# A change to a kernel

A Trainium2 kernel in Tile. Each change is traced through the code before it is run; then its result is given, and at the end why.

## The inputs

From the reference program:

~~~python
kernel_name = 'mk_prb_d1_jaxref_r8_c9dc63'
_drawn_inputs = setup_inputs
def setup_inputs(seed: int=0):
    np.random.seed(seed)
    _w = jnp.asarray
    def _L0_attn_setup():
        import jax, jax.numpy as jnp
        import numpy as np
        HEADS = 16
        SCALE = 8.0
        EPS = 1e-12
        def _l2norm(t):
            n = jnp.sqrt(jnp.sum(t * t, axis=-1, keepdims=True))
            return t / jnp.maximum(n, EPS)
        key = jax.random.key(seed)
        k0, k1, k2, k3, k4 = jax.random.split(key, 5)
        b, n, d = (1, 512, 128)
        w_scale = 1.0 / np.sqrt(d)
        return {'x': jax.random.normal(k0, (b, n, d), dtype=jnp.float32), 'Wq': jax.random.normal(k1, (d, d), dtype=jnp.float32) * w_scale, 'Wk': jax.random.normal(k2, (d, d), dtype=jnp.float32) * w_scale, 'Wv': jax.random.normal(k3, (d, d), dtype=jnp.float32) * w_scale, 'Wo': jax.random.normal(k4, (d, d), dtype=jnp.float32) * w_scale}
    _L0_attn_in = _L0_attn_setup()
    def _L0_ffn_setup():
        import jax, jax.numpy as jnp
        import numpy as np
        B, S, H, M, E, K = (4, 256, 128, 512, 8, 2)
        key = jax.random.key(seed)
        ks = jax.random.split(key, 6)
        x = jax.random.normal(ks[0], (B, S, H), dtype=jnp.float32)
        Wr = jax.random.normal(ks[1], (E, H), dtype=jnp.float32) * (1.0 / np.sqrt(H))
        W1 = jax.random.normal(ks[2], (E, M, H), dtype=jnp.float32) * np.sqrt(2.0 / (H + M))
        b1 = jax.random.normal(ks[3], (E, M), dtype=jnp.float32) * 1e-06
        W2 = jax.random.normal(ks[4], (E, H, M), dtype=jnp.float32) * np.sqrt(2.0 / (H + M))
        b2 = jax.random.normal(ks[5], (E, H), dtype=jnp.float32) * 1e-06
        return {'x': x, 'Wr': Wr, 'W1': W1, 'b1': b1, 'W2': W2, 'b2': b2}
    _L0_ffn_in = _L0_ffn_setup()
    _d = {'L0_attn_x': _L0_attn_in['x'], 'L0_attn_Wq': _L0_attn_in['Wq'], 'L0_attn_Wk': _L0_attn_in['Wk'], 'L0_attn_Wv': _L0_attn_in['Wv'], 'L0_attn_Wo': _L0_attn_in['Wo'], 'L0_ffn_Wr': _L0_ffn_in['Wr'], 'L0_ffn_W1': _L0_ffn_in['W1'], 'L0_ffn_b1': _L0_ffn_in['b1'], 'L0_ffn_W2': _L0_ffn_in['W2'], 'L0_ffn_b2': _L0_ffn_in['b2']}
    _x0 = _d['L0_attn_x']
    _d['L0_attn_x'] = jax.random.normal(jax.random.fold_in(jax.random.key(seed), 1), (16, 512, 128), dtype=_x0.dtype)
    del _x0
    return _d
def setup_inputs(seed=0):
    import zlib
    import numpy as np
    out = dict(_drawn_inputs(seed))
    spreads = {}
    factors = {}
    for name, (base, spread) in spreads.items():
        noise = np.random.default_rng([zlib.crc32(name.encode()), seed]).standard_normal(out[name].shape)
        drawn = base * np.exp(spread * noise) if base else spread * noise
        out[name] = jnp.asarray(drawn.astype(out[name].dtype))
    for name, factor in factors.items():
        out[name] = (out[name] * factor).astype(out[name].dtype)
    return out
~~~

## The kernel

This version passes the check below.

~~~python
from contextlib import ExitStack
import concourse.bass as bass
import concourse.tile as tile
from concourse import mybir
from concourse.bass import ts
from concourse.masks import make_identity
from concourse._compat import with_exitstack
F32 = mybir.dt.float32
I32 = mybir.dt.int32
AF = mybir.ActivationFunctionType
ALU = mybir.AluOpType
AX = mybir.AxisListType
PSUM = bass.MemoryType.PSUM
HEADS = 16
SCALE = 8.0
L2_EPS = 1e-12
LN_EPS = 1e-5
@with_exitstack
def attention_moe_kernel(
    ctx: ExitStack,
    tc: tile.TileContext,
    x: bass.AP,
    wq: bass.AP,
    wk: bass.AP,
    wv: bass.AP,
    wo: bass.AP,
    wrT: bass.AP,
    w1T: bass.AP,
    b1T: bass.AP,
    w2T: bass.AP,
    b2: bass.AP,
    out: bass.AP,
):
    nc = tc.nc
    B, S, D = x.shape
    E = wrT.shape[1]
    M = w1T.shape[2]
    P = 128
    NC = S // P
    NM = M // P
    DH = D // HEADS
    VW = 32
    NQKV = 3 * D
    NG = 4
    GB = 4
    LAG = 1
    T = B * S
    NT = B * NC
    BT = 2 * P
    NB = 2 * T // BT + E - 1
    NR = 3
    NFILL = -(-NB * BT // (P * NR))
    SLOTS = NFILL * P * NR
    ROW = D + 2
    FIRST = B - 3
    const = ctx.enter_context(tc.tile_pool(name="const", bufs=1))
    keep = ctx.enter_context(tc.tile_pool(name="keep", bufs=1))
    x_sb = []
    def load_x(b):
        t = keep.tile([P, NC, D], F32, tag=f"x{b}", name=f"x{b}")
        nc.sync.dma_start(t, x[b].rearrange("(c p) d -> p c d", p=P))
        x_sb.append(t)
    wall = const.tile([P, NQKV], F32, name="wall")
    wr_sb = const.tile([P, 32], F32, name="wr_sb")
    wo_sb = const.tile([P, D], F32, name="wo_sb")
    b1_sb = const.tile([P, E, NM], F32, name="b1_sb")
    nc.vector.memset(wr_sb, 0.0)
    nc.scalar.dma_start(wr_sb[:, :E], wrT)
    for n, w in enumerate((wq, wk, wv)):
        nc.scalar.dma_start(wall[:, n * D : (n + 1) * D], w)
    nc.scalar.dma_start(wo_sb, wo)
    nc.scalar.dma_start(b1_sb, b1T)
    for b in range(B):
        load_x(b)
    dram = ctx.enter_context(
        tc.tile_pool(name="dram", bufs=1, space=bass.MemoryType.DRAM)
    )
    slots = dram.tile([SLOTS, ROW], F32, name="slots")
    results = dram.tile([2 * T, D], F32, name="results")
    ident = const.tile([P, P], F32, name="ident")
    make_identity(nc, ident)
    hm4 = const.tile([P, NG, P // (NG * DH)], F32, name="hm4")
    nc.gpsimd.memset(hm4, 1.0)
    for sign, base in ((1, 0), (-1, DH - 1)):
        nc.gpsimd.affine_select(
            out=hm4,
            in_=hm4,
            compare_op=ALU.is_ge,
            fill=0.0,
            base=base,
            pattern=[[-sign * DH, NG], [-sign * NG * DH, P // (NG * DH)]],
            channel_multiplier=sign,
        )
    hmask = const.tile([P, NG], F32, name="hmask")
    nc.vector.tensor_reduce(hmask, hm4, AX.X, ALU.add)
    tri = const.tile([P, E, E], F32, name="tri")
    nc.gpsimd.memset(tri, 1.0)
    nc.gpsimd.affine_select(
        out=tri,
        in_=tri,
        compare_op=ALU.is_gt,
        fill=0.0,
        base=0,
        pattern=[[1, E], [-1, E]],
        channel_multiplier=0,
    )
    xnT = [keep.tile([P, S], F32, tag=f"xnT{b}", name=f"xnT{b}") for b in range(B)]
    wsel = keep.tile([P, 2, NT], F32, name="wsel")
    pos = keep.tile([P, 2, NT], I32, name="pos")
    bexp = keep.tile([P, NB], F32, name="bexp")
    bexp_i = keep.tile([P, NB], I32, name="bexp_i")
    bias1 = keep.tile([P, NB, NM], F32, name="bias1")
    mv = keep.tile([P, NT, 2], F32, name="mv")
    rstd = keep.tile([P, NT], F32, name="rstd")
    with ExitStack() as actx:
        actx.enter_context(
            tc.manual_schedule(engines={mybir.EngineType.PE, mybir.EngineType.SP})
        )
        pool = lambda name, bufs, **kw: actx.enter_context(
            tc.tile_pool(name=name, bufs=bufs, **kw)
        )
        p2 = pool("p2", 2)
        sm = pool("sm", 2)
        exp_p = pool("exp_p", 5)
        ps_sim = pool("ps_sim", 3, space=PSUM)
        ps_av = pool("ps_av", 1, space=PSUM)
        ps_m = pool("ps_m", 1, space=PSUM)
        def misc(name):
            return ps_m.tile([P, 512], F32, tag="misc", name=name)
        def stats(b0):
            for b in range(b0, b0 + GB):
                st = sm.tile([P, NC, 6], F32, tag="st", name=f"st{b}")
                for c in range(NC):
                    nc.vector.bn_stats(st[:, c], x_sb[b][:, c])
                    nc.vector.bn_aggr(mv[:, b * NC + c], st[:, c])
            cols = slice(b0 * NC, (b0 + GB) * NC)
            sd = sm.tile([P, GB * NC], F32, tag="sd", name=f"sd{b0}")
            nc.vector.tensor_scalar_add(sd, mv[:, cols, 1], LN_EPS)
            nc.scalar.activation(sd, sd, AF.Sqrt)
            nc.vector.reciprocal(rstd[:, cols], sd)
        vaugs = [
            p2.tile([P, NC, HEADS, VW], F32, tag=f"vaug{n}", name=f"vaug{n}", bufs=1)
            for n in range(2)
        ]
        def normalise(b):
            if b % GB == 0:
                stats(b)
            for c in range(NC):
                i = b * NC + c
                nc.gpsimd.tensor_scalar(
                    rows[:, i, :D], x_sb[b][:, c], mv[:, i, 0:1], rstd[:, i : i + 1],
                    ALU.subtract, ALU.mult,
                )
            half = ps_sim.tile([P, 2, S], F32, tag="sim", name=f"xnt{b}")
            for c in range(NC):
                nc.tensor.transpose(half[:, 0, ts(c, P)], rows[:, b * NC + c, :D], ident)
            nc.scalar.copy(xnT[b], half[:, 0])
        def route(b0):
            n = GB * NC
            cols = slice(b0 * NC, b0 * NC + n)
            lt = misc(f"lt{b0}")
            for g in range(GB):
                nc.tensor.matmul(
                    lt[32 * g : 32 * g + 32], wr_sb, xnT[b0 + g], start=True, stop=True
                )
            ltT = p2.tile([P, S], F32, tag="oa", name=f"ltT{b0}")
            nc.vector.tensor_copy(ltT, lt)
            half = ps_sim.tile([P, 2, S], F32, tag="sim", name=f"lg{b0}")
            for c in range(NC):
                nc.tensor.transpose(half[:, 0, ts(c, P)], ltT[:, ts(c, P)], ident)
            three = [P, n, E]
            def new(name, shape=three):
                return rs.tile(shape, F32, tag=name, name=f"{name}{b0}")
            lg, val, pr = new("lg"), new("val"), new("pr")
            nc.vector.tensor_copy(
                lg.rearrange("p (g c) e -> p c g e", g=GB),
                half[:, 0].rearrange("p (c g w) -> p c g w", g=GB, w=32)[:, :, :, :E],
            )
            wide = lambda t: t.unsqueeze(2).to_broadcast(three)
            tops, seen = [], lg
            for k in range(2):
                mx, at = new(f"mx{k}", [P, n]), new(f"at{k}", [P, n])
                sel = sels[k][:, cols]
                nc.vector.tensor_reduce(mx, seen, AX.X, ALU.max)
                nc.vector.tensor_tensor(val, seen, wide(mx), ALU.is_equal)
                nc.vector.tensor_mul(val, val, back_e.unsqueeze(1).to_broadcast(three))
                nc.vector.tensor_reduce(at, val, AX.X, ALU.max)
                nc.vector.tensor_tensor(sel, val, wide(at), ALU.is_equal)
                if not k:
                    nc.vector.tensor_scalar(
                        rows[:, cols, D + 1], at, -1.0, float(E), ALU.mult, ALU.add
                    )
                    rest = new("rest")
                    nc.vector.scalar_tensor_tensor(
                        rest, sel, -3.0e38, lg, ALU.mult, ALU.add
                    )
                    seen = rest
                tops.append(mx)
            nc.vector.tensor_sub(pr, lg, wide(tops[0]))
            nc.scalar.activation(pr, pr, AF.Exp)
            two = new("two", [P, 2, n])
            for k in range(2):
                nc.vector.tensor_sub(two[:, k], tops[k], tops[0])
            nc.scalar.activation(two, two, AF.Exp)
            sums = new("sums", [P, n])
            nc.vector.tensor_reduce(sums, pr, AX.X, ALU.add)
            nc.vector.reciprocal(sums, sums)
            nc.vector.tensor_mul(
                two, two, sums.unsqueeze(1).to_broadcast([P, 2, n])
            )
            nc.vector.tensor_add(sums, two[:, 0], two[:, 1])
            nc.vector.reciprocal(sums, sums)
            nc.vector.tensor_mul(
                wsel[:, :, cols], two, sums.unsqueeze(1).to_broadcast([P, 2, n])
            )
        def place():
            def wide(name, n=NT):
                t = exp_p.tile([P, 2, S], F32, tag="ex", name=name)
                return t.rearrange("p a s -> p (a s)")[:, : n * E].rearrange(
                    "p (n e) -> p n e", e=E
                )
            both = wide("both")
            nc.vector.tensor_add(both, sels[0], sels[1])
            half = ps_sim.tile([P, 2, S], F32, tag="sim", name="before")
            before, count = half[:, 0].rearrange("p (n e) -> p n e", e=E), half[:, 1]
            for e in range(E):
                nc.tensor.matmul(
                    count[:NT, e : e + 1], both[:, :, e], ones[:, 0:1],
                    start=True, stop=True,
                )
            cnt = rs.tile([NT, E], F32, tag="cnt", name="cnt")
            nc.vector.tensor_copy(cnt, count[:NT, :E])
            early = wide("early")[:NT]
            nc.vector.tensor_mul(
                early,
                cnt.unsqueeze(1).to_broadcast([NT, NT, E]),
                upper[:NT, :NT].unsqueeze(2).to_broadcast([NT, NT, E]),
            )
            nc.tensor.matmul(before, upper, both, start=True, stop=False)
            nc.tensor.matmul(before, ones[:NT], early, start=False, stop=True)
            total = misc("total")
            nc.tensor.matmul(total[:, :E], ones[:NT], cnt, start=True, stop=True)
            many = T // BT
            more = rs.tile([P, E, many], F32, tag="more", name="more")
            nblk = rs.tile([P, E], F32, tag="nblk", name="nblk")
            start = rs.tile([P, E], F32, tag="start", name="start")
            end = rs.tile([P, E], F32, tag="end", name="end")
            tot = rs.tile([P, E], F32, tag="tot", name="tot")
            nc.vector.tensor_copy(tot, total[:, :E])
            nc.vector.tensor_tensor(
                more,
                tot.unsqueeze(2).to_broadcast([P, E, many]),
                steps_bt.unsqueeze(1).to_broadcast([P, E, many]),
                ALU.is_gt,
            )
            nc.vector.tensor_reduce(nblk, more, AX.X, ALU.add)
            sq = rs.tile([P, E, E], F32, tag="sq", name="sq")
            nc.vector.tensor_mul(
                sq, tri, nblk.unsqueeze(1).to_broadcast([P, E, E])
            )
            nc.vector.tensor_reduce(start, sq, AX.X, ALU.add)
            nc.vector.tensor_add(end, start, nblk)
            nc.vector.tensor_single_scalar(start, start, float(BT), ALU.mult)
            slot = wide("slot")
            nc.vector.tensor_add(
                slot, before, start.unsqueeze(1).to_broadcast([P, NT, E])
            )
            for k in range(2):
                mine = wide(f"mine{k}")
                at = rs.tile([P, NT], F32, tag="slot_k", name=f"slot_k{k}")
                nc.vector.tensor_mul(mine, slot, sels[k])
                nc.vector.tensor_reduce(at, mine, AX.X, ALU.add)
                nc.vector.tensor_copy(pos[:, k], at)
            past = wide("past", NB)
            nc.vector.tensor_tensor(
                past,
                iota_b.unsqueeze(2).to_broadcast([P, NB, E]),
                end.unsqueeze(1).to_broadcast([P, NB, E]),
                ALU.is_ge,
            )
            nc.vector.tensor_reduce(bexp, past, AX.X, ALU.add)
            nc.vector.tensor_scalar_min(bexp, bexp, float(E - 1))
            nc.vector.tensor_copy(bexp_i, bexp)
            nc.vector.tensor_tensor(
                past,
                bexp.unsqueeze(2).to_broadcast([P, NB, E]),
                iota_b[:, :E].unsqueeze(1).to_broadcast([P, NB, E]),
                ALU.is_equal,
            )
            for m in range(NM):
                part_m = wide(f"part_m{m}", NB)
                nc.vector.tensor_mul(
                    part_m, past, b1_sb[:, :, m].unsqueeze(1).to_broadcast([P, NB, E])
                )
                nc.vector.tensor_reduce(bias1[:, :, m], part_m, AX.X, ALU.add)
        sent = []
        def send(k, i):
            sent.append(nc.gpsimd.indirect_dma_start(
                slots[:, :],
                bass.IndirectOffsetOnAxis(ap=pos[:, k, i : i + 1], axis=0),
                rows[:, i],
                None,
            ))
            apart(sent[-1], "sent")
        def apart(ins, group):
            tc.declare_no_dep(ins.ins, group=group, reason="rows of their own")
            tc.add_to_no_dep_group(group, ins.ins)
        live = {}
        def prep(b):
            st = live[b] = {}
            qkv = p2.tile([P, NC, NQKV], F32, tag="qkv", name=f"qkv{b}")
            vaug = vaugs[b % 2]
            qkn = p2.tile([P, NC, 2 * D], F32, tag="qkn", name=f"qkn{b}")
            qT = p2.tile([P, S], F32, tag="qT", name=f"qT{b}")
            kT = p2.tile([P, NG, S], F32, tag="kT", name=f"kT{b}")
            st.update(vaug=vaug, qT=qT, kT=kT)
            def proj(c):
                pp = misc(f"proj{b}_{c}")
                nc.tensor.matmul(
                    pp[:, :NQKV], xnT[b][:, ts(c, P)], wall, start=True, stop=True
                )
                nc.scalar.copy(qkv[:, c], pp[:, :NQKV])
            def l2norm():
                nc.gpsimd.tensor_copy(
                    vaug[:, :, :, 0:DH],
                    qkv[:, :, 2 * D : 3 * D].rearrange("p c (h d) -> p c h d", d=DH),
                )
                nc.gpsimd.tensor_mul(qkn, qkv[:, :, : 2 * D], qkv[:, :, : 2 * D])
                ss = sm.tile([P, NC, 2 * HEADS], F32, tag="ss", name=f"ss{b}")
                nc.vector.tensor_reduce(
                    ss, qkn.rearrange("p c (h d) -> p c h d", d=DH), AX.X, ALU.add
                )
                nc.vector.tensor_scalar_max(ss, ss, L2_EPS * L2_EPS)
                nc.scalar.activation(ss, ss, AF.Sqrt)
                rn = sm.tile([P, NC, 2 * HEADS], F32, tag="rn", name=f"rn{b}")
                nc.vector.reciprocal(rn, ss)
                nc.vector.tensor_mul(
                    qkn.rearrange("p c (h d) -> p c h d", d=DH),
                    qkv[:, :, : 2 * D].rearrange("p c (h d) -> p c h d", d=DH),
                    rn.unsqueeze(3).to_broadcast([P, NC, 2 * HEADS, DH]),
                )
            def tq():
                pt = misc(f"qt{b}")
                for c in range(NC):
                    nc.tensor.transpose(pt[:, ts(c, P)], qkn[:, c, :D], ident)
                nc.vector.tensor_copy(qT, pt)
            def tk():
                pt = misc(f"kt{b}")
                for c in range(NC):
                    nc.tensor.transpose(pt[:, ts(c, P)], qkn[:, c, D:], ident)
                nc.vector.tensor_copy(kT[:, NG - 1], pt)
                for r in range(NG):
                    nc.vector.tensor_scalar_mul(
                        kT[:, r], kT[:, NG - 1], hmask[:, r : r + 1]
                    )
            return [lambda c=c: proj(c) for c in range(NC)] + [
                l2norm, gap, gap, gap, gap, tq, tk,
            ]
        def gap():
            pass
        def part(b, r, av):
            oa = p2.tile([P, S], F32, tag="oa", name=f"oa{b}_{r}")
            nc.vector.tensor_copy(oa, av)
            def back():
                pt = misc(f"back{b}_{r}")
                for c in range(NC):
                    nc.tensor.transpose(pt[:, ts(c, P)], oa[:, ts(c, P)], ident)
                sums = pt.rearrange("p (a v) -> p a v", v=VW)
                den = sm.tile([P, NC * NG], F32, tag="den", name=f"den{b}_{r}")
                nc.vector.reciprocal(den, sums[:, :, DH])
                o = live[b]["o"].rearrange("p c (g r d) -> p (c g) r d", r=NG, d=DH)
                nc.vector.tensor_mul(
                    o[:, :, r],
                    sums[:, :, 0:DH],
                    den.unsqueeze(2).to_broadcast([P, NC * NG, DH]),
                )
            return [gap, back]
        def finish(b):
            st = live[b]
            oT = p2.tile([P, S], F32, tag="oT", name=f"oT{b}")
            def to():
                pt = misc(f"ot{b}")
                for c in range(NC):
                    nc.tensor.transpose(pt[:, ts(c, P)], st["o"][:, c], ident)
                nc.scalar.copy(oT, pt)
            def wout():
                po = misc(f"po{b}")
                for c in range(NC):
                    nc.tensor.matmul(
                        po[:, ts(c, P)], oT[:, ts(c, P)], wo_sb, start=True, stop=True
                    )
                xb = x_sb[b].rearrange("p c d -> p (c d)")
                nc.vector.tensor_add(xb, po, xb)
                del live[b]
            return [gap, to, gap, wout] + ([lambda: combine(b)] if b >= FIRST else [])
        stages = (((0, 0),), ((1, 0), (3, (NC - 1) * P)), ((2, 0),))
        def scores(b, r, stage):
            st = live[b]
            blocks = stages[stage]
            width = sum((NC - j) * P for j, _ in blocks)
            halves = [
                ps_sim.tile([P, 2, S], F32, tag="sim", name=f"sim{b}_{r}_{stage}_{n}")
                for n in range(2)
            ]
            for j, col in blocks:
                for g in range(NG):
                    rows = slice(32 * g, 32 * g + 32)
                    nc.tensor.matmul(
                        halves[g // 2][:, g % 2, col : col + (NC - j) * P],
                        st["kT"][rows, r, ts(j, P)],
                        st["qT"][rows, j * P :],
                        start=True,
                        stop=True,
                    )
            exps = []
            for n, half in enumerate(halves):
                ex = exp_p.tile([P, 2, S], F32, tag="ex", name=f"ex{b}_{r}_{stage}_{n}")
                nc.scalar.activation(
                    ex[:, :, :width], half[:, :, :width], AF.Exp, scale=SCALE
                )
                for _, col in blocks:
                    diag = ex[:, :, col : col + P]
                    nc.gpsimd.affine_select(
                        out=diag,
                        in_=diag,
                        compare_op=ALU.is_ge,
                        fill=0.0,
                        base=0,
                        pattern=[[0, 2], [1, P]],
                        channel_multiplier=-1,
                    )
                exps.append(ex)
            return exps
        def weigh(b, r, stage, ex, av):
            vaug = live[b]["vaug"]
            for j, col in stages[stage]:
                for g in range(NG):
                    nc.tensor.matmul(
                        av[32 * g : 32 * g + VW, j * P :],
                        vaug[:, j, NG * g + r],
                        ex[g // 2][:, g % 2, col : col + (NC - j) * P],
                        start=(j == 0),
                        stop=(j == 2),
                    )
        rctx = ExitStack()
        rs = rctx.enter_context(tc.tile_pool(name="rs", bufs=1))
        rows = rs.tile([P, NT, ROW], F32, name="rows")
        sels = [
            rs.tile([P, NT, E], F32, tag=f"sel{k}", name=f"sel{k}") for k in range(2)
        ]
        ones = rs.tile([P, P], F32, name="ones")
        nc.gpsimd.memset(ones, 1.0)
        upper = rs.tile([P, P], F32, name="upper")
        nc.gpsimd.affine_select(
            out=upper, in_=ones, compare_op=ALU.is_gt, fill=0.0, base=0,
            pattern=[[1, P]], channel_multiplier=-1,
        )
        count_up = rs.tile([P, NB], I32, name="count_up")
        iota_b = rs.tile([P, NB], F32, name="iota_b")
        steps_bt = rs.tile([P, T // BT], F32, name="steps_bt")
        back_e = rs.tile([P, E], F32, name="back_e")
        fill = rs.tile([P, NR, ROW], F32, name="fill")
        def counting(out, n, first, step, per_partition):
            nc.gpsimd.iota(
                count_up[:, :n], pattern=[[step, n]], base=first,
                channel_multiplier=per_partition,
            )
            nc.vector.tensor_copy(out, count_up[:, :n])
        nc.gpsimd.memset(fill, 0.0)
        nc.gpsimd.memset(fill[:, :, D : D + 1], float(2 * T))
        for k in range(NFILL):
            nc.scalar.dma_start(
                slots[k * P * NR : (k + 1) * P * NR].rearrange("(p r) w -> p r w", r=NR),
                fill,
            )
        counting(rows[:, :, D], NT, 0, 2 * P, 2)
        counting(iota_b, NB, 0, 1, 0)
        counting(steps_bt, T // BT, 0, BT, 0)
        counting(back_e, E, E, -1, 0)
        for t in vaugs:
            nc.gpsimd.memset(t, 0.0)
            nc.gpsimd.memset(t[:, :, :, DH : DH + 1], 1.0)
        for b in range(B):
            normalise(b)
            if b % GB == GB - 1:
                route(b - GB + 1)
        place()
        sends = [lambda k=k, i=i: send(k, i) for i in range(NT) for k in range(2)]
        for step in prep(0):
            step()
        pending = []
        ends, steps = [], []
        def go():
            if sends:
                sends.pop(0)()
            step = ends.pop(0) if ends else gap
            if step is gap and steps:
                step = steps.pop(0)
            step()
        def weigh_pending():
            b, r, stage, ex, av = pending.pop(0)
            weigh(b, r, stage, ex, av)
            if stage == len(stages) - 1:
                ends.extend(part(b, r, av) + (finish(b) if r == NG - 1 else []))
        def open_experts():
            for name, bufs in (("w_p", 3), ("g_p", 2), ("y_p", 3)):
                ep[name] = actx.enter_context(tc.tile_pool(name=name, bufs=bufs))
        ep = {}
        def fetch(i):
            e = nc.sync.value_load(bexp_i[0:1, i : i + 1], min_val=0, max_val=E - 1)
            xg = ep["w_p"].tile([P, 2, ROW], F32, tag="xg", name=f"xg{i}")
            w1 = ep["w_p"].tile([P, M], F32, tag="w1", name=f"w1_{i}")
            w2 = ep["w_p"].tile([P, NM, D], F32, tag="w2", name=f"w2_{i}")
            bb = ep["w_p"].tile([P, D], F32, tag="bb", name=f"bb{i}")
            nc.sync.dma_start(
                xg, slots[i * BT : (i + 1) * BT].rearrange("(c p) w -> p c w", p=P)
            )
            nc.sync.dma_start(w1, w1T[:, bass.ds(e, 1)].rearrange("p a m -> p (a m)"))
            nc.sync.dma_start(
                w2, w2T[:, bass.ds(e, 1)].rearrange("p a m d -> p (a m) d")
            )
            nc.sync.dma_start(bb, b2[bass.ds(e, 1)].to_broadcast([P, D]))
            return xg, w1, w2, bb
        def turn(i, got):
            xg = got[0]
            pt = misc(f"xgt{i}")
            for c in range(2):
                nc.tensor.transpose(pt[:, ts(c, P)], xg[:, c, :D], ident)
            xgT = ep["g_p"].tile([P, BT], F32, tag="xgT", name=f"xgT{i}")
            nc.vector.tensor_copy(xgT, pt[:, :BT])
            return xgT
        def hidden(i, got, xgT):
            half = ps_sim.tile([P, 2, S], F32, tag="sim", name=f"ph{i}")
            ph = half.rearrange("p a (b s) -> p (a b) s", s=BT)
            gT = ep["g_p"].tile([P, NM, BT], F32, tag="gT", name=f"gT{i}")
            for m in range(NM):
                nc.tensor.matmul(
                    ph[:, m], got[1][:, ts(m, P)], xgT, start=True, stop=True
                )
                nc.scalar.activation(
                    gT[:, m], ph[:, m], AF.Gelu, bias=bias1[:, i, m : m + 1]
                )
            return gT
        def mix(i, got, gT):
            xg, _, w2, bb = got
            to = ep["y_p"].tile([P, 2], I32, tag="to", name=f"to{i}")
            nc.vector.scalar_tensor_tensor(
                to, xg[:, :, D + 1], bexp[:, i : i + 1], xg[:, :, D],
                ALU.not_equal, ALU.add,
            )
            av = ps_av.tile([P, S], F32, tag="av", name=f"py{i}")
            py = av.rearrange("p (c d) -> p c d", d=D)
            for c in range(2):
                for m in range(NM):
                    nc.tensor.matmul(
                        py[:, c], gT[:, m, ts(c, P)], w2[:, m],
                        start=(m == 0), stop=(m == NM - 1),
                    )
            y = ep["y_p"].tile([P, 2, D], F32, tag="y", name=f"y{i}")
            nc.vector.tensor_add(
                y, py[:, :2], bb.unsqueeze(1).to_broadcast([P, 2, D])
            )
            for c in range(2):
                apart(
                    nc.gpsimd.indirect_dma_start(
                        results[:, :],
                        bass.IndirectOffsetOnAxis(ap=to[:, c : c + 1], axis=0),
                        y[:, c],
                        None,
                        bounds_check=2 * T - 1,
                        oob_is_err=False,
                    ),
                    "results",
                )
        def experts():
            got = {0: fetch(0)}
            xgT = {0: turn(0, got[0])}
            ahead = None
            for i in range(NB):
                if i + 1 < NB:
                    got[i + 1] = fetch(i + 1)
                gT = hidden(i, got[i], xgT.pop(i))
                if i + 1 < NB:
                    xgT[i + 1] = turn(i + 1, got[i + 1])
                if ahead is not None:
                    mix(*ahead)
                ahead = (i, got.pop(i), gT)
            mix(*ahead)
        back_in = {}
        def bring(b):
            yt = ep["g_p"].tile([P, NC, 2, D], F32, tag="yt", name=f"yt{b}")
            nc.sync.dma_start(
                yt,
                results[2 * S * b : 2 * S * (b + 1)].rearrange(
                    "(c p k) d -> p c k d", p=P, k=2
                ),
            )
            back_in[b] = yt
        def combine(b):
            if not back_in:
                bring(b)
            if b + 1 < B:
                bring(b + 1)
            yt = back_in.pop(b)
            for c in range(NC):
                i = b * NC + c
                for k in range(2):
                    nc.vector.scalar_tensor_tensor(
                        x_sb[b][:, c], yt[:, c, k], wsel[:, k, i : i + 1], x_sb[b][:, c],
                        ALU.mult, ALU.add,
                    )
            nc.sync.dma_start(out[b].rearrange("(c p) d -> p c d", p=P), x_sb[b])
        def flush():
            while pending:
                weigh_pending()
            while ends or steps:
                go()
        for b in range(B):
            if b + 1 < B:
                steps += prep(b + 1)
            if b == FIRST:
                flush()
                while sends:
                    go()
                rctx.close()
                open_experts()
                experts()
                late = [lambda n=n: combine(n) for n in range(FIRST)]
            live[b]["o"] = p2.tile([P, NC, D], F32, tag="o", name=f"o{b}")
            for r in range(NG):
                av = None
                for stage in range(len(stages)):
                    if stage == 0:
                        av = ps_av.tile([P, S], F32, tag="av", name=f"av{b}_{r}")
                    ex = scores(b, r, stage)
                    go()
                    pending.append((b, r, stage, ex, av))
                    if len(pending) > LAG:
                        weigh_pending()
                    go()
                    if b >= FIRST and late:
                        late.pop(0)()
            while steps:
                go()
        flush()
        while late:
            late.pop(0)()
def kernel(**inputs):
    import numpy as np
    import concourse.bacc as bacc
    from concourse.bass_utils import run_bass_kernel_spmd
    P = 128
    w1 = np.asarray(inputs["L0_ffn_W1"])
    w2 = np.asarray(inputs["L0_ffn_W2"])
    b1 = np.asarray(inputs["L0_ffn_b1"])
    E, M, D = w1.shape
    laid_out = {
        "x": inputs["L0_attn_x"],
        "wq": inputs["L0_attn_Wq"],
        "wk": inputs["L0_attn_Wk"],
        "wv": inputs["L0_attn_Wv"],
        "wo": inputs["L0_attn_Wo"],
        "wrT": np.asarray(inputs["L0_ffn_Wr"]).T,
        "w1T": w1.transpose(2, 0, 1),
        "b1T": b1.reshape(E, M // P, P).transpose(2, 0, 1),
        "w2T": w2.reshape(E, D, M // P, P).transpose(3, 0, 2, 1),
        "b2": inputs["L0_ffn_b2"],
    }
    nc = bacc.Bacc("TRN2", target_bir_lowering=False, num_devices=1)
    arrays, args = {}, []
    for name, a in laid_out.items():
        a = np.ascontiguousarray(a)
        arrays[f"in_{name}_dram"] = a
        args.append(
            nc.dram_tensor(
                f"in_{name}_dram", a.shape, mybir.dt.from_np(a.dtype), kind="ExternalInput"
            ).ap()
        )
    shape = np.asarray(inputs["L0_attn_x"]).shape
    args.append(nc.dram_tensor("out_0_dram", shape, F32, kind="ExternalOutput").ap())
    with tile.TileContext(nc) as tc:
        attention_moe_kernel(tc, *args)
    r = run_bass_kernel_spmd(nc, [arrays], core_ids=[0])
    return r.results[0]["out_0_dram"]
~~~

## The check

Each version is built for the chip and then run in the instruction-level simulator with its race detector on. The run must end, and the outputs must be finite and agree with the reference within bounds. A version can fail by a data race, a semaphore race, a deadlock, NaN or inf, wrong values, a read of memory that it has not written, or a refusal by the build. The simulator fills memory that was never written with NaN and refuses most reads of bytes that still belong to an earlier tile. Tile gives a tile its slot at its first write; tiles of one tag take their slots in the order in which the code first writes them, while other ready work may be reordered; a deadlock over slots is found when the kernel is built.

## Change 1, to the kernel above

~~~diff
--- before.py
+++ after.py
@@ -112,6 +112,7 @@
     bias1 = keep.tile([P, NB, NM], F32, name="bias1")
     mv = keep.tile([P, NT, 2], F32, name="mv")
     rstd = keep.tile([P, NT], F32, name="rstd")
+    shift = keep.tile([P, NT], F32, name="shift")
     with ExitStack() as actx:
         actx.enter_context(
             tc.manual_schedule(engines={mybir.EngineType.PE, mybir.EngineType.SP})
@@ -138,43 +139,46 @@
             nc.vector.tensor_scalar_add(sd, mv[:, cols, 1], LN_EPS)
             nc.scalar.activation(sd, sd, AF.Sqrt)
             nc.vector.reciprocal(rstd[:, cols], sd)
+            nc.vector.scalar_tensor_tensor(
+                shift[:, cols], mv[:, cols, 0], -1.0, rstd[:, cols], ALU.mult, ALU.mult
+            )
         vaugs = [
             p2.tile([P, NC, HEADS, VW], F32, tag=f"vaug{n}", name=f"vaug{n}", bufs=1)
             for n in range(2)
         ]
         def normalise(b):
-            if b % GB == 0:
-                stats(b)
             for c in range(NC):
                 i = b * NC + c
-                nc.gpsimd.tensor_scalar(
-                    rows[:, i, :D], x_sb[b][:, c], mv[:, i, 0:1], rstd[:, i : i + 1],
-                    ALU.subtract, ALU.mult,
-                )
-            half = ps_sim.tile([P, 2, S], F32, tag="sim", name=f"xnt{b}")
+                nc.scalar.activation(
+                    rows[:, i, :D], x_sb[b][:, c], AF.Identity,
+                    bias=shift[:, i : i + 1], scale=rstd[:, i : i + 1],
+                )
+            pt = misc(f"xnt{b}")
             for c in range(NC):
-                nc.tensor.transpose(half[:, 0, ts(c, P)], rows[:, b * NC + c, :D], ident)
-            nc.scalar.copy(xnT[b], half[:, 0])
-        def route(b0):
-            n = GB * NC
-            cols = slice(b0 * NC, b0 * NC + n)
+                nc.tensor.transpose(pt[:, ts(c, P)], rows[:, b * NC + c, :D], ident)
+            nc.scalar.copy(xnT[b], pt)
+        def logits(b0):
             lt = misc(f"lt{b0}")
             for g in range(GB):
                 nc.tensor.matmul(
                     lt[32 * g : 32 * g + 32], wr_sb, xnT[b0 + g], start=True, stop=True
                 )
-            ltT = p2.tile([P, S], F32, tag="oa", name=f"ltT{b0}")
-            nc.vector.tensor_copy(ltT, lt)
-            half = ps_sim.tile([P, 2, S], F32, tag="sim", name=f"lg{b0}")
+            ltT[b0] = p2.tile([P, S], F32, tag="oa", name=f"ltT{b0}")
+            nc.vector.tensor_copy(ltT[b0], lt)
+        ltT = {}
+        def route(b0):
+            n = GB * NC
+            cols = slice(b0 * NC, b0 * NC + n)
+            pt = misc(f"lg{b0}")
             for c in range(NC):
-                nc.tensor.transpose(half[:, 0, ts(c, P)], ltT[:, ts(c, P)], ident)
+                nc.tensor.transpose(pt[:, ts(c, P)], ltT[b0][:, ts(c, P)], ident)
             three = [P, n, E]
             def new(name, shape=three):
                 return rs.tile(shape, F32, tag=name, name=f"{name}{b0}")
             lg, val, pr = new("lg"), new("val"), new("pr")
             nc.vector.tensor_copy(
                 lg.rearrange("p (g c) e -> p c g e", g=GB),
-                half[:, 0].rearrange("p (c g w) -> p c g w", g=GB, w=32)[:, :, :, :E],
+                pt.rearrange("p (c g w) -> p c g w", g=GB, w=32)[:, :, :, :E],
             )
             wide = lambda t: t.unsqueeze(2).to_broadcast(three)
             tops, seen = [], lg
@@ -293,15 +297,16 @@
                     part_m, past, b1_sb[:, :, m].unsqueeze(1).to_broadcast([P, NB, E])
                 )
                 nc.vector.tensor_reduce(bias1[:, :, m], part_m, AX.X, ALU.add)
-        sent = []
+        selects, sends = [], []
         def send(k, i):
-            sent.append(nc.gpsimd.indirect_dma_start(
-                slots[:, :],
-                bass.IndirectOffsetOnAxis(ap=pos[:, k, i : i + 1], axis=0),
-                rows[:, i],
-                None,
-            ))
-            apart(sent[-1], "sent")
+            with tc.issue_after(selects[-1].ins):
+                dma = nc.gpsimd.indirect_dma_start(
+                    slots[:, :],
+                    bass.IndirectOffsetOnAxis(ap=pos[:, k, i : i + 1], axis=0),
+                    rows[:, i],
+                    None,
+                )
+            apart(dma, "sent")
         def apart(ins, group):
             tc.declare_no_dep(ins.ins, group=group, reason="rows of their own")
             tc.add_to_no_dep_group(group, ins.ins)
@@ -420,7 +425,7 @@
                 )
                 for _, col in blocks:
                     diag = ex[:, :, col : col + P]
-                    nc.gpsimd.affine_select(
+                    selects.append(nc.gpsimd.affine_select(
                         out=diag,
                         in_=diag,
                         compare_op=ALU.is_ge,
@@ -428,7 +433,7 @@
                         base=0,
                         pattern=[[0, 2], [1, P]],
                         channel_multiplier=-1,
-                    )
+                    ))
                 exps.append(ex)
             return exps
         def weigh(b, r, stage, ex, av):
@@ -469,7 +474,7 @@
         nc.gpsimd.memset(fill, 0.0)
         nc.gpsimd.memset(fill[:, :, D : D + 1], float(2 * T))
         for k in range(NFILL):
-            nc.scalar.dma_start(
+            nc.sync.dma_start(
                 slots[k * P * NR : (k + 1) * P * NR].rearrange("(p r) w -> p r w", r=NR),
                 fill,
             )
@@ -480,19 +485,26 @@
         for t in vaugs:
             nc.gpsimd.memset(t, 0.0)
             nc.gpsimd.memset(t[:, :, :, DH : DH + 1], 1.0)
-        for b in range(B):
-            normalise(b)
-            if b % GB == GB - 1:
-                route(b - GB + 1)
-        place()
-        sends = [lambda k=k, i=i: send(k, i) for i in range(NT) for k in range(2)]
+        stats(0)
+        normalise(0)
         for step in prep(0):
             step()
+        for b in range(GB, B, GB):
+            stats(b)
+        router = []
+        for b in range(B):
+            if b:
+                router.append(lambda b=b: normalise(b))
+            if b % GB == GB - 1:
+                router.append(lambda b=b - GB + 1: logits(b))
+                router.append(lambda b=b - GB + 1: route(b))
+        router.append(place)
+        router.append(lambda: sends.extend(
+            lambda k=k, i=i: send(k, i) for i in range(NT) for k in range(2)
+        ))
         pending = []
         ends, steps = [], []
         def go():
-            if sends:
-                sends.pop(0)()
             step = ends.pop(0) if ends else gap
             if step is gap and steps:
                 step = steps.pop(0)
@@ -503,7 +515,7 @@
             if stage == len(stages) - 1:
                 ends.extend(part(b, r, av) + (finish(b) if r == NG - 1 else []))
         def open_experts():
-            for name, bufs in (("w_p", 3), ("g_p", 2), ("y_p", 3)):
+            for name, bufs in (("w_p", 3), ("g_p", 2), ("y_p", 6)):
                 ep[name] = actx.enter_context(tc.tile_pool(name=name, bufs=bufs))
         ep = {}
         def fetch(i):
@@ -537,6 +549,7 @@
                 nc.tensor.matmul(
                     ph[:, m], got[1][:, ts(m, P)], xgT, start=True, stop=True
                 )
+            for m in range(NM):
                 nc.scalar.activation(
                     gT[:, m], ph[:, m], AF.Gelu, bias=bias1[:, i, m : m + 1]
                 )
@@ -580,6 +593,9 @@
                 if i + 1 < NB:
                     got[i + 1] = fetch(i + 1)
                 gT = hidden(i, got[i], xgT.pop(i))
+                if pending:
+                    weigh_pending()
+                go()
                 if i + 1 < NB:
                     xgT[i + 1] = turn(i + 1, got[i + 1])
                 if ahead is not None:
@@ -619,9 +635,8 @@
             if b + 1 < B:
                 steps += prep(b + 1)
             if b == FIRST:
-                flush()
                 while sends:
-                    go()
+                    sends.pop(0)()
                 rctx.close()
                 open_experts()
                 experts()
@@ -634,6 +649,10 @@
                         av = ps_av.tile([P, S], F32, tag="av", name=f"av{b}_{r}")
                     ex = scores(b, r, stage)
                     go()
+                    if router:
+                        router.pop(0)()
+                    if sends:
+                        sends.pop(0)()
                     pending.append((b, r, stage, ex, av))
                     if len(pending) > LAG:
                         weigh_pending()
~~~

### Trace

1. The hunks, in order. B=16, S=512, D=128, NC=4, NT=64, GB=4, FIRST=13.
 - `shift` is a new keep tile, [128,64] F32, 256 bytes.
 - `stats` adds a vector op that writes `shift`.
 - `normalise(b)` loses its `stats` call, uses `nc.scalar.activation` Identity, and transposes into PSUM tag "misc".
 - `route` splits into `logits` (tag "oa") and `route` (tag "misc").
 - `send` goes under `tc.issue_after(selects[-1].ins)`, and `selects` collects the affine_selects.
 - The fill DMAs of `slots` move to `nc.sync`.
 - The prologue runs only `stats(0)`, `normalise(0)`, `prep(0)` and the other `stats`. The rest goes into the `router` list.
 - `y_p` goes from 3 to 6 bufs, and the Gelu activations get a loop of their own.
 - `experts` calls `weigh_pending` and `go`, and the `flush` before it is gone.
 - The inner loop pops `router` and `sends` after its first `go()`.

2. Does `shift` hold the right value? It is (mean · -1) · rstd, so rstd·x + shift = (x − mean)·rstd. ScalarE computes `func(scale * in + bias)` with [128,1] pointer operands from SBUF. `stats(0)` writes columns 0..15 before `normalise(0)` reads columns 0..3. `stats(4)`, `stats(8)` and `stats(12)` come before any router entry. The value and the operands are sound.

3. Does "misc" fit? `pt` is [128,512] F32 = 2048 bytes, one bank. `xnt`, `lt` and `lg` are each consumed by a copy that the code writes before the next misc tile. The view of `pt` as (c 4, g 4, w 32) covers 512 columns. This closes.

4. The router count. `normalise` gives 15 entries, `logits` and `route` give 8, `place` 1, and the extension of `sends` 1: 25 in total. One is popped per inner step, with 12 inner steps per batch and 156 before b=13. The 25th step fills `sends` with 128 entries and pops one in the same step, so the last goes out at step 152. Any leftover would be drained by `while sends: sends.pop(0)()`. The count closes.

5. Order between router and `prep`. At b=0 the loop runs `steps += prep(1)`, which returns `proj(0)`, `proj(1)`, `proj(2)`, `proj(3)`, `l2norm`, gaps, `tq`, `tk`. Before the loop, `prep(0)` was run directly and `ends, steps = [], []`. Therefore at b=0, r=0, stage=0, `steps[0]` is `proj(0)` of batch 1. The lines then run in this order:
 - `ex = scores(b, r, stage)`
 - `go()`
 - `if router: router.pop(0)()`

 Question: does the first `go()` touch `xnT[1]` before `normalise(1)`? In `go`, `ends` is empty, so `step = gap`. The test `if step is gap and steps` holds, and `steps.pop(0)` gives `proj(0)`. It issues `nc.tensor.matmul(pp[:, :NQKV], xnT[b][:, ts(c, P)], wall, ...)` with b=1 and c=0, which reads `xnT[1][:, 0:128]`.

6. Who has written `xnT[1]` by then? The only writer of any `xnT[b]` is `nc.scalar.copy(xnT[b], pt)` in `normalise(b)`. The prologue now calls `normalise(0)` only. `normalise(1)` is `router[0]`, popped after this `go()`. In the old code the loop `for b in range(B): normalise(b)` stood ahead of everything, and that loop was removed. `xnT[1]` is a separate keep tile with its own tag `xnT1`, so no earlier tile's data stands in for it. `prep`'s `b` is a parameter, so late binding does not turn the read into `xnT[0]`.

7. Could scheduling repair it? Dependencies follow the traced order. The read comes first, so the later copy becomes a write after a read rather than the source of the value. PE is under `manual_schedule`, where `proj(0)` stands ahead of the transposes of `normalise(1)`. Nothing can make the copy precede the matmul. The first read of `xnT[1]` meets bytes nobody wrote.

8. Later trips. The second `go()` of the first inner step comes after `router.pop(0)()`, so `proj(1)` of batch 1 finds `xnT[1]` written. For b=1, `prep(2)` starts at inner step 13, and `normalise(2)` was the second router entry. Batch 3 onwards is further ahead. Only `proj(0)` of batch 1 is early, and it is early on every schedule.

9. `place` in the middle of the loop. At its pop, tag "ex" has 5 bufs: two tiles of the pending step and two of the current one are live. `both` takes the fifth. `early` can follow `both`, because the count matmuls and `matmul(before, upper, both)` stand before the matmul that needs `early`. `slot` can take `early`'s buffer. `mine0` then needs another while `slot` is live. The PE instructions of `place` are all past by then, and the next PE work includes `weigh` of the pending step, which frees two. No cycle is seen.

10. `sends` under `issue_after`. `selects[-1]` exists because `scores` runs first. The edge goes to an earlier Pool instruction, so it cannot point forward. `rctx.close()` comes after every send. This closes.

11. `experts` with work pending. One entry (b=12, r=3, stage 2) is left. `weigh_pending` comes after `hidden(0)` and `part` copies `av` to `oa` at once, before the first `mix` writes its `ps_av` tile. The steps of `finish(12)` then drain one per block over 71 blocks, and `live[12]` stays until `wout`. This closes.

12. Space, in bytes per partition. const 3152, keep 69288, p2 69632, sm 2496, exp_p 20480: 165048. rs is 40688 + 2496 + 1696 = 44880, which gives 209928 against about 208 KiB. About 2,900 remain, and the growth there is 256. In the expert phase w_p 16944, g_p 18432 and y_p 6192 give 206616. Both fit.

13. The fill DMAs on `nc.sync` write `slots` before the sends in traced order, and Tile keeps that dependency. The split Gelu loop reads four column ranges of one `half` tile after their matmuls. Both close.

14. Weighing. One fault is certain: `proj(0)` of batch 1 reads `xnT[1]` before its only writer. It comes in the first inner step, ahead of all output. It should surface as a read of memory never written. NaN spreading into the output is the second form it could take, and a build complaint over a tile with no slot the third. The forecast is a failure by an unwritten read.

Verdict before the run: it reads memory that it has not written, or goes out of bounds (chance of passing: 4 in 100).

### Result

The version read memory that it had not written, or went out of bounds.

~~~text
RuntimeError: Attempt to read data for sbuf tensor xnT1_123 (id: 31) accessed memory that's uninitialized
~~~

## Trying a fix

Steps 5 and 6 of the trace found this fault: the tensor `xnT1_123` (id 31) in the message is `xnT1`, read by `proj(0)` of batch 1 in the first `go()`. The repair must trace `normalise(1)` ahead of it, so the router entry moves before that call.

~~~diff
--- before.py
+++ after.py
@@ -649,7 +649,7 @@
                         av = ps_av.tile([P, S], F32, tag="av", name=f"av{b}_{r}")
                     ex = scores(b, r, stage)
-                    go()
                     if router:
                         router.pop(0)()
+                    go()
                     if sends:
                         sends.pop(0)()
~~~

`normalise(1)` now writes `xnT[1]` before any batch 1 projection, and later batches stay further ahead. The 25 router entries keep their steps, and no space changes. `place` stays at step 24, where `prep(2)` has drained, so the moved `go()` adds no matmul between `place` and `weigh`. What remains is a second fault that the early stop hid: slots of "ex", pending work inside `experts`, or the order of the sends. Chance of passing: 76 in 100.

The patched version passed the check.

The run confirms that popping `router` before the first `go()` lets the version pass in the simulator; the patched version was not run on a chip. The patch cures the fault: the copy into `xnT[1]` is now traced before the matmul that reads it. It gives up no part of the change. Calling `normalise(1)` before the main loop, with the router's own call for batch 1 skipped, would also put that copy before the read.

## Why change 1 failed

Tile takes its dependencies from the traced order, so a copy traced later cannot feed an earlier read. That order comes from the code; the refusal of unwritten bytes is the checker's half. The first kernel was protected by its loop over all batches, with `normalise(b)` before any `prep`.

A chip would be harmed, as the code shows: the projections of batch 1's first 128 rows would come from whatever SBUF held, and later rows of that batch attend to them. Not run on a chip.

The trace in hindsight. Steps 5 to 7 decided it, and they hold. Recounted: 25 router entries, last send at inner step 152 of 156, 71 expert blocks, 209928 bytes with `rs` open and 206616 in the expert phase. The pass of the patched version, with all 25 entries at their old steps, settles for the simulator the doubts over the "ex" slots, the pending entry kept through `experts`, space, `issue_after` and the fill DMAs.

To carry over. When a setup loop is turned into a queue that is drained inside the main loop, check that each queued writer is popped before the first step that reads its tile, starting with the first trip. Here the first pop was the tight one, and every later batch had ample lead.
